# Cross-attention followed by a top-two mixture-of-experts feed-forward block

A Trainium2 kernel in raw Bass, and a series of changes to it. Each change is traced through the code, then its result is given.

The kernel handles 1024 tokens as two halves of 512. It normalises, attends over 64-token sequences, adds the residual, normalises again and routes each token to two of eight experts beside a shared feed-forward path. Each engine runs its own instruction stream: the tensor engine fills the eight PSUM banks, the scalar and vector engines evacuate them, GpSimd does the weights' low-part splits and running sums, and the sync and scalar engines issue the loads. The expert loop takes two experts per trip with step number `s = 4 * i + 2 * p + h`, where `p` selects one of two weight buffers and `h` the token half. All ordering between engines comes from semaphores, and in the expert loop their counts are expressed in `s`, `e`, `i` and `p`. The first three pairs run in a hardware loop on each compute engine and the last pair is written out after it.

## The inputs

The reference program's inputs, by name, type and shape:

~~~text
x: float32 [16, 64, 128]
ctx_1024: float32 [16, 64, 128]
L0_xattn_Wq: float32 [128, 128]
L0_xattn_bq: float32 [128]
L0_xattn_Wk: float32 [128, 128]
L0_xattn_bk: float32 [128]
L0_xattn_Wv: float32 [128, 128]
L0_xattn_bv: float32 [128]
L0_ffn_gate_w: float32 [8, 128]
L0_ffn_w1: float32 [8, 128, 128]
L0_ffn_b1: float32 [8, 128]
L0_ffn_w2: float32 [8, 128, 128]
L0_ffn_b2: float32 [8, 128]
L0_ffn_w3: float32 [8, 128, 128]
L0_ffn_b3: float32 [8, 128]
L0_ffn_sw1: float32 [256, 128]
L0_ffn_sw2: float32 [256, 128]
L0_ffn_sw3: float32 [128, 256]
~~~

## The kernel

This version passes the check below.

~~~python
from contextlib import ExitStack
import concourse.bass as bass
from concourse import mybir
F32 = mybir.dt.float32
F32R = mybir.dt.float32r
BF16 = mybir.dt.bfloat16
ALU = mybir.AluOpType
ACT = mybir.ActivationFunctionType
AX_X = mybir.AxisListType.X
P = 128
EPS = 1e-5
DMA = 16
COL_BQ, COL_BK = 0, 1
PARTS, PART_ROWS = 3, 32
def xattn_moe_ffn_kernel(nc, x, ctx_t, wq, wk, wv, cols, bv, gate_t, sw12_t, sw3_t,
                         w13_t, w2_t, b3_rows, ident, onehots, rank_weight, out_t):
    T = ctx_t.shape[1]
    NT = T // P
    G = 2
    HALF = T // G
    TH = NT // G
    S = 64
    E = w2_t.shape[0]
    C = sw3_t.shape[0]
    PAIRS = E // 2
    SCALE = 1.0 / float(P) ** 0.5
    assert P == 128 and HALF == 512 and C == 2 and E == 8
    with ExitStack() as ctx:
        def sb(name, shape, dt=F32):
            return ctx.enter_context(nc.sbuf_tensor(name, shape, dt))
        def sem(name):
            return ctx.enter_context(nc.semaphore(name))
        x_sb = sb("x_sb", [P, NT, P])
        ctx_sb = sb("ctx_sb", [P, T])
        wq_sb, wk_sb, wv_sb = sb("wq_sb", [P, P]), sb("wk_sb", [P, P]), sb("wv_sb", [P, P])
        cols_sb = sb("cols_sb", [P, 2])
        bv_sb = sb("bv_sb", [P, P])
        gate_sb = sb("gate_sb", [P, E])
        sw12_sb = sb("sw12_sb", [P, 2 * C, P])
        sw3_sb = sb("sw3_sb", [P, C, P])
        b3_sb = sb("b3_sb", [P, P])
        ident_sb = sb("ident_sb", [P, P])
        onehots_sb = sb("onehots_sb", [P, 2 * E])
        rank_sb = sb("rank_sb", [P, E])
        ident_bf = sb("ident_bf", [P, P], BF16)
        stats = sb("stats", [P, 2, NT, 6])
        mean_var = sb("mean_var", [P, 2, NT, 2])
        var_eps = sb("var_eps", [P, 2, NT])
        rstd = sb("rstd", [P, 2, NT])
        minus_half = sb("minus_half", [P, NT])
        xn1 = sb("xn1", [P, NT, P])
        xn1_t = sb("xn1_t", [P, T])
        q_t, k_t = sb("q_t", [P, T]), sb("k_t", [P, T])
        v_sb = sb("v_sb", [P, NT, P])
        x_bv = sb("x_bv", [P, NT, P])
        score_max = sb("score_max", [P, NT])
        shifted = sb("shifted", [P, NT, S])
        probs = sb("probs", [P, NT, P])
        probs_t = sb("probs_t", [P, NT, P])
        prob_sum = sb("prob_sum", [P, NT])
        prob_rsum = sb("prob_rsum", [P, NT])
        x2 = sb("x2", [P, NT, P])
        xn2 = sb("xn2", [P, NT, P])
        x2_t = sb("x2_t", [P, T])
        xn2_t = sb("xn2_t", [P, T])
        small = {n: sb("route_" + n, [P, NT, E]) for n in (
            "shifted", "exp", "score", "eq", "key", "first", "rest", "second", "mask", "masked", "r1", "r2")}
        per_tile = {n: sb("route_" + n, [P, NT]) for n in (
            "lmax", "sum", "rsum", "max1", "key1", "max2", "key2")}
        route = sb("route", [P, NT, P], BF16)
        route_t = sb("route_t", [P, T], BF16)
        pick_score = sb("pick_score", [P, E, P], BF16)
        pick_b3 = sb("pick_b3", [P, E, P], BF16)
        b3_part = sb("b3_part", [P, P], BF16)
        b3_q1 = sb("b3_q1", [P, P], BF16)
        b3_r1 = sb("b3_r1", [P, P])
        b3_q2 = sb("b3_q2", [P, P], BF16)
        b3_r2 = sb("b3_r2", [P, P])
        gate_act = sb("gate_act", [P, C, HALF])
        gated = sb("gated", [P, C, HALF])
        z_t = sb("z_t", [P, T])
        y_t = sb("y_t", [P, T])
        w13_raw = [sb(f"w13_raw{p}", [P, 2, P]) for p in range(2)]
        w13_hi = [sb(f"w13_hi{p}", [P, 2, P], F32R) for p in range(2)]
        w13_lo = [sb(f"w13_lo{p}", [P, 2, P], F32R) for p in range(2)]
        w2_sb = [sb(f"w2_sb{p}", [P, P + 2]) for p in range(2)]
        xs = [sb(f"xs{h}", [P, HALF]) for h in range(G)]
        xs_hi = [sb(f"xs_hi{h}", [P, HALF], F32R) for h in range(G)]
        xs_lo = [sb(f"xs_lo{h}", [P, HALF], F32R) for h in range(G)]
        hidden = [sb(f"hidden{h}", [P, HALF]) for h in range(G)]
        x3 = [sb(f"x3{h}", [P, HALF]) for h in range(G)]
        prod = [sb(f"prod{h}", [P, HALF]) for h in range(G)]
        bank = [ctx.enter_context(nc.psum_tensor(f"bank{i}", [P, 512], F32)) for i in range(8)]
        ps_k = ps_q = ps_x2t = ps_z = ps_a1 = [bank[0], bank[1]]
        ps_v = ps_av = ps_a3 = [bank[2], bank[3]]
        ps_xn1t = ps_pt = ps_xn2t = ps_a2 = [bank[4], bank[5]]
        ps_scores = ps_bcast = [bank[6], bank[7]]
        ps_logits = bank[7][:, 0:NT * E].rearrange("p (t e) -> p t e", e=E)
        ps_route_t = bank[7][:, :].bitcast(BF16)
        ps_gate = lambda g, c: bank[g] if c == 0 else bank[6]
        ps_up = lambda g, c: bank[2 + g] if c == 0 else bank[4 + g]
        ld = {n: sem("ld_" + n) for n in (
            "x0", "x1", "ctx0", "ctx1", "wq", "wk", "wv", "cols", "bv", "gate", "sw12", "sw3",
            "b3", "ident", "onehots", "rank")}
        ld_w13 = [sem(f"ld_w13_{p}") for p in range(2)]
        ld_w2 = [sem(f"ld_w2_{p}") for p in range(2)]
        stored = sem("stored")
        (kt_mm, v_mm, xn1t_mm, q_mm, scores_mm, pt_mm, av_mm, x2t_mm, xn2t_mm, logits_mm,
         gate_mm, up_mm, route_mm, bcast_mm, a1_mm, a3_mm, a2_mm) = (sem(n) for n in (
            "kt_mm", "v_mm", "xn1t_mm", "q_mm", "scores_mm", "pt_mm", "av_mm", "x2t_mm", "xn2t_mm", "logits_mm",
            "gate_mm", "up_mm", "route_mm", "bcast_mm", "a1_mm", "a3_mm", "a2_mm"))
        (kt_out, v_out, xn1t_out, q_out, exps, pt_out, x2t_out, xn2t_out, route_exp, silus,
         route_out, x3_out, xs_hi_out, w_hi_out, picks_score, ident_cast) = (sem(n) for n in (
            "kt_out", "v_out", "xn1t_out", "q_out", "exps", "pt_out", "x2t_out", "xn2t_out", "route_exp", "silus",
            "route_out", "x3_out", "xs_hi_out", "w_hi_out", "picks_score", "ident_cast"))
        (stat_dve, var_ready, xn1_ready, smax_ready, shift_ready, psum_ready, rsum_ready, x2_ready, xn2_ready,
         route_step, route_shift, route_rows, gated_ready, xs_out, xs_lo_out, prod_out) = (sem(n) for n in (
            "stat_dve", "var_ready", "xn1_ready", "smax_ready", "shift_ready", "psum_ready", "rsum_ready", "x2_ready",
            "xn2_ready", "route_step", "route_shift", "route_rows", "gated_ready", "xs_out", "xs_lo_out", "prod_out"))
        (consts_ready, zeros_ready, var_eps_out, rstd_out, xbv_out, b3_step, pick_b3_ready, w_lo_out, y_out) = (
            sem(n) for n in (
                "consts_ready", "zeros_ready", "var_eps_out", "rstd_out", "xbv_out", "b3_step", "pick_b3_ready",
                "w_lo_out", "y_out"))
        tok = lambda g: slice(g * HALF, (g + 1) * HALF)
        tile = lambda t: slice(t * P, (t + 1) * P)
        tiles = lambda g: slice(g * TH, (g + 1) * TH)
        in_half = lambda t: slice((t % TH) * P, (t % TH + 1) * P)
        x_rows = x.rearrange("(t p) d -> p t d", p=P)
        block = ctx.enter_context(nc.Block())
        @block.sync
        def _(sp):
            sp.dma_start(x_sb[:, tiles(0), :], x_rows[:, tiles(0), :]).then_inc(ld["x0"], DMA)
            sp.dma_start(wk_sb[:], wk).then_inc(ld["wk"], DMA)
            sp.dma_start(ctx_sb[:, tok(0)], ctx_t[:, tok(0)]).then_inc(ld["ctx0"], DMA)
            sp.dma_start(x_sb[:, tiles(1), :], x_rows[:, tiles(1), :]).then_inc(ld["x1"], DMA)
            sp.dma_start(ctx_sb[:, tok(1)], ctx_t[:, tok(1)]).then_inc(ld["ctx1"], DMA)
            sp.dma_start(b3_sb[:], b3_rows).then_inc(ld["b3"], DMA)
            sp.dma_start(gate_sb[:], gate_t).then_inc(ld["gate"], DMA)
            sp.dma_start(rank_sb[:], rank_weight.partition_broadcast(P)).then_inc(ld["rank"], DMA)
            sp.dma_start(sw12_sb[:], sw12_t).then_inc(ld["sw12"], DMA)
            sp.dma_start(sw3_sb[:], sw3_t.rearrange("c h d -> h c d")).then_inc(ld["sw3"], DMA)
            for p in range(2):
                sp.dma_start(w13_raw[p][:], w13_t[p]).then_inc(ld_w13[p], DMA)
                sp.dma_start(w2_sb[p][:], w2_t[p]).then_inc(ld_w2[p], DMA)
            with sp.Fori(0, PAIRS - 1) as i:
                for p in range(2):
                    sp.wait_ge(w_lo_out, 2 * i + p + 1)
                    sp.dma_start(w13_raw[p][:], w13_t[bass.ds(2 * i + p + 2, 1)].rearrange("o d c h -> (o d) c h")
                                 ).then_inc(ld_w13[p], DMA)
                    sp.wait_ge(prod_out, G + 4 * i + 2 * p + 2)
                    sp.dma_start(w2_sb[p][:], w2_t[bass.ds(2 * i + p + 2, 1)].rearrange("o h d -> (o h) d")
                                 ).then_inc(ld_w2[p], DMA)
            for h in range(G):
                sp.wait_ge(y_out, G + 2 * (E - 1) + h + 1)
                sp.dma_start(out_t[:, tok(h)], y_t[:, tok(h)]).then_inc(stored, DMA)
            sp.wait_ge(stored, DMA * G)
        @block.gpsimd
        def _(pool):
            nc.gpsimd.memset(minus_half[:], -0.5).then_inc(consts_ready, 1)
            nc.gpsimd.memset(probs[:], 0.0).then_inc(zeros_ready, 1)
            nc.gpsimd.memset(route[:], 0.0).then_inc(zeros_ready, 1)
            def rsqrt_var(norm, g):
                pool.wait_ge(var_ready, G * norm + g + 1)
                nc.gpsimd.tensor_scalar(var_eps[:, norm, tiles(g)], mean_var[:, norm, tiles(g), 1], EPS, None,
                                        ALU.add).then_inc(var_eps_out, 1)
                pool.wait_ge(var_eps_out, G * norm + g + 1)
                pool.wait_ge(consts_ready, 1)
                nc.gpsimd.tensor_tensor(rstd[:, norm, tiles(g)], var_eps[:, norm, tiles(g)], minus_half[:, tiles(g)],
                                        ALU.pow).then_inc(rstd_out, 1)
            rsqrt_var(0, 0)
            rsqrt_var(0, 1)
            pool.wait_ge(ld["bv"], DMA)
            for g in range(G):
                pool.wait_ge(ld[f"x{g}"], DMA)
                nc.gpsimd.tensor_tensor(x_bv[:, tiles(g), :], x_sb[:, tiles(g), :],
                                        bv_sb[:, :].unsqueeze(1).to_broadcast([P, TH, P]), ALU.add
                                        ).then_inc(xbv_out, 1)
            pool.wait_ge(ld["b3"], DMA)
            nc.gpsimd.tensor_copy(b3_q1[:], b3_sb[:]).then_inc(b3_step, 1)
            pool.wait_ge(b3_step, 1)
            nc.gpsimd.tensor_tensor(b3_r1[:], b3_sb[:], b3_q1[:], ALU.subtract).then_inc(b3_step, 1)
            pool.wait_ge(b3_step, 2)
            nc.gpsimd.tensor_copy(b3_q2[:], b3_r1[:]).then_inc(b3_step, 1)
            pool.wait_ge(b3_step, 3)
            nc.gpsimd.tensor_tensor(b3_r2[:], b3_r1[:], b3_q2[:], ALU.subtract).then_inc(b3_step, 1)
            pool.wait_ge(b3_step, 4)
            nc.gpsimd.tensor_copy(b3_part[:], b3_r2[:]).then_inc(b3_step, 1)
            pool.wait_ge(b3_step, 5)
            nc.gpsimd.tensor_copy(b3_part[0:PART_ROWS, :], b3_q1[0:PART_ROWS, :]).then_inc(b3_step, 1)
            nc.gpsimd.tensor_copy(b3_part[PART_ROWS:2 * PART_ROWS, :], b3_q2[PART_ROWS:2 * PART_ROWS, :]
                                  ).then_inc(b3_step, 1)
            pool.wait_ge(b3_step, 7)
            pool.wait_ge(ld["onehots"], DMA)
            nc.gpsimd.tensor_tensor(pick_b3[:], b3_part[:, :].unsqueeze(1).to_broadcast([P, E, P]),
                                    onehots_sb[:, E:2 * E].unsqueeze(2).to_broadcast([P, E, P]), ALU.mult
                                    ).then_inc(pick_b3_ready, 1)
            rsqrt_var(1, 0)
            rsqrt_var(1, 1)
            def split_low(e, p, i):
                pool.wait_ge(w_hi_out, e + 1)
                nc.gpsimd.tensor_tensor(w13_lo[p][:], w13_raw[p][:], w13_hi[p][:].bitcast(F32), ALU.subtract
                                        ).then_inc(w_lo_out, 1)
            split_low(0, 0, 0)
            for g in range(G):
                pool.wait_ge(prod_out, g + 1)
                pool.wait_ge(x2t_out, g + 1)
                nc.gpsimd.tensor_tensor(y_t[:, tok(g)], x2_t[:, tok(g)], z_t[:, tok(g)], ALU.add).then_inc(y_out, 1)
            def add_pair(i, last):
                for p in range(2):
                    for h in range(G):
                        s = 4 * i + 2 * p + h
                        if h == 1 and not (last and p == 1):
                            split_low(2 * i + p + 1, 1 - p, i)
                        pool.wait_ge(prod_out, G + s + 1)
                        pool.wait_ge(y_out, s + 1)
                        nc.gpsimd.tensor_tensor(y_t[:, tok(h)], y_t[:, tok(h)], prod[h][:], ALU.add
                                                ).then_inc(y_out, 1)
            with pool.Fori(0, PAIRS - 1) as i:
                add_pair(i, False)
            add_pair(PAIRS - 1, True)
        @block.scalar
        def _(act):
            act.dma_start(ident_sb[:], ident).then_inc(ld["ident"], DMA)
            act.dma_start(cols_sb[:], cols).then_inc(ld["cols"], DMA)
            act.dma_start(wv_sb[:], wv).then_inc(ld["wv"], DMA)
            act.dma_start(wq_sb[:], wq).then_inc(ld["wq"], DMA)
            act.dma_start(bv_sb[:], bv.partition_broadcast(P)).then_inc(ld["bv"], DMA)
            act.dma_start(onehots_sb[:], onehots).then_inc(ld["onehots"], DMA)
            act.wait_ge(ld["ident"], DMA)
            nc.scalar.activation(ident_bf[:], ident_sb[:], ACT.Copy).then_inc(ident_cast, 1)
            act.wait_ge(ld["cols"], DMA)
            def evac_k(g):
                act.wait_ge(kt_mm, g + 1)
                nc.scalar.activation(k_t[:, tok(g)], ps_k[g][:], ACT.Identity, bias=cols_sb[:, COL_BK:COL_BK + 1]
                                     ).then_inc(kt_out, 1)
            def evac_v(g):
                act.wait_ge(v_mm, g + 1)
                nc.scalar.activation(v_sb[:, tiles(g), :], ps_v[g][:].rearrange("p (t d) -> p t d", d=P), ACT.Copy
                                     ).then_inc(v_out, 1)
            def evac_xn1t(g):
                act.wait_ge(xn1t_mm, g + 1)
                nc.scalar.activation(xn1_t[:, tok(g)], ps_xn1t[g][:], ACT.Copy).then_inc(xn1t_out, 1)
            def evac_q(g):
                act.wait_ge(q_mm, g + 1)
                nc.scalar.activation(q_t[:, tok(g)], ps_q[g][:], ACT.Identity, bias=cols_sb[:, COL_BQ:COL_BQ + 1]
                                     ).then_inc(q_out, 1)
            evac_k(0)
            evac_v(0)
            evac_k(1)
            evac_xn1t(0)
            evac_v(1)
            evac_q(0)
            evac_xn1t(1)
            evac_q(1)
            act.wait_ge(ld["onehots"], DMA)
            nc.scalar.activation(pick_score[:], onehots_sb[:, 0:E].unsqueeze(2).to_broadcast([P, E, P]), ACT.Copy
                                 ).then_inc(picks_score, 1)
            act.wait_ge(zeros_ready, 1)
            for g in range(G):
                act.wait_ge(shift_ready, g + 1)
                for b in range(2):
                    rows = slice(b * S, (b + 1) * S)
                    nc.scalar.activation(probs[rows, tiles(g), rows], shifted[rows, tiles(g), :], ACT.Exp,
                                         scale=SCALE).then_inc(exps, 1)
            for g in range(G):
                act.wait_ge(pt_mm, g + 1)
                nc.scalar.activation(probs_t[:, tiles(g), :], ps_pt[g][:].rearrange("p (t d) -> p t d", d=P), ACT.Copy
                                     ).then_inc(pt_out, 1)
            for g in range(G):
                act.wait_ge(xn2t_mm, g + 1)
                nc.scalar.activation(xn2_t[:, tok(g)], ps_xn2t[g][:], ACT.Copy).then_inc(xn2t_out, 1)
                act.wait_ge(x2t_mm, g + 1)
                nc.scalar.activation(x2_t[:, tok(g)], ps_x2t[g][:], ACT.Copy).then_inc(x2t_out, 1)
            act.wait_ge(route_shift, 1)
            nc.scalar.activation(small["exp"][:], small["shifted"][:], ACT.Exp).then_inc(route_exp, 1)
            def split_high(e, p, loads):
                act.wait_ge(ld_w13[p], loads)
                nc.scalar.activation(w13_hi[p][:], w13_raw[p][:], ACT.Copy).then_inc(w_hi_out, 1)
            def shared_silu(g, c):
                act.wait_ge(gate_mm, C * g + c + 1)
                if g >= 1:
                    act.wait_ge(gated_ready, C * (g - 1) + c + 1)
                nc.scalar.activation(gate_act[:, c, :], ps_gate(g, c)[:], ACT.Silu).then_inc(silus, 1)
            shared_silu(0, 0)
            shared_silu(0, 1)
            split_high(0, 0, DMA)
            shared_silu(1, 0)
            act.wait_ge(route_mm, 1)
            nc.scalar.activation(route_t[:], ps_route_t, ACT.Copy).then_inc(route_out, 1)
            shared_silu(1, 1)
            def round_xs(s, h):
                act.wait_ge(xs_out, s + 1)
                nc.scalar.activation(xs_hi[h][:], xs[h][:], ACT.Copy).then_inc(xs_hi_out, 1)
            round_xs(0, 0)
            round_xs(1, 1)
            def expert_pair(i, last):
                for p in range(2):
                    e = 2 * i + p
                    for h in range(G):
                        s = 4 * i + 2 * p + h
                        if h == 0:
                            act.wait_ge(ld_w2[p], DMA * (i + 1))
                        act.wait_ge(a1_mm, s + 1)
                        act.wait_ge(a2_mm, s + 1)
                        nc.scalar.activation(hidden[h][:], ps_a1[h][:], ACT.Silu,
                                             bias=w2_sb[p][:, P:P + 1]).then_inc(silus, 1)
                        act.wait_ge(a3_mm, s + 1)
                        act.wait_ge(prod_out, s + 1)
                        nc.scalar.activation(x3[h][:], ps_a3[h][:], ACT.Copy).then_inc(x3_out, 1)
                        if h == 0 and not (last and p == 1):
                            act.wait_ge(a3_mm, 2 * e)
                            split_high(e + 1, 1 - p, DMA * (i + 1 + p))
                        if not (last and p == 1):
                            round_xs(s + 2, h)
            with act.Fori(0, PAIRS - 1) as i:
                expert_pair(i, False)
            expert_pair(PAIRS - 1, True)
        @block.vector
        def _(dve):
            def stats_of(norm, t, src):
                nc.vector.bn_stats(stats[:, norm, t, :], src[:, t, :]).then_inc(stat_dve, 1)
            def aggregate(norm, t):
                dve.wait_ge(stat_dve, norm * NT + t + 1)
                ins = nc.vector.bn_aggr(mean_var[:, norm, t, :], stats[:, norm, t, :])
                if t % TH == TH - 1:
                    ins.then_inc(var_ready, 1)
            def normalise(norm, t, src, dst, ready):
                nc.vector.tensor_scalar(dst[:, t, :], src[:, t, :], mean_var[:, norm, t, 0:1],
                                        rstd[:, norm, t:t + 1], ALU.subtract, ALU.mult).then_inc(ready, 1)
            for g in range(G):
                dve.wait_ge(ld[f"x{g}"], DMA)
                for t in range(g * TH, (g + 1) * TH):
                    stats_of(0, t, x_sb)
                for t in range(g * TH, (g + 1) * TH):
                    aggregate(0, t)
            for g in range(G):
                dve.wait_ge(rstd_out, g + 1)
                for t in range(g * TH, (g + 1) * TH):
                    normalise(0, t, x_sb, xn1, xn1_ready)
            for g in range(G):
                scores = ps_scores[g][:, 0:TH * S].rearrange("p (t k) -> p t k", k=S)
                dve.wait_ge(scores_mm, g + 1)
                nc.vector.reduce_max(score_max[:, tiles(g)], scores, AX_X).then_inc(smax_ready, 1)
                dve.wait_ge(smax_ready, g + 1)
                nc.vector.tensor_tensor(shifted[:, tiles(g), :], scores,
                                        score_max[:, tiles(g)].unsqueeze(2).to_broadcast([P, TH, S]),
                                        ALU.subtract).then_inc(shift_ready, 1)
            for g in range(G):
                for b in range(2):
                    rows = slice(b * S, (b + 1) * S)
                    dve.wait_ge(exps, 2 * g + b + 1)
                    nc.vector.reduce_sum(prob_sum[rows, tiles(g)], probs[rows, tiles(g), rows], AX_X
                                         ).then_inc(psum_ready, 1)
                dve.wait_ge(psum_ready, 2 * g + 2)
                nc.vector.reciprocal(prob_rsum[:, tiles(g)], prob_sum[:, tiles(g)]).then_inc(rsum_ready, 1)
            def x2_half(g):
                dve.wait_ge(rsum_ready, g + 1)
                dve.wait_ge(xbv_out, g + 1)
                dve.wait_ge(av_mm, g + 1)
                for t in range(g * TH, (g + 1) * TH):
                    nc.vector.scalar_tensor_tensor(out=x2[:, t, :], in0=ps_av[g][:, in_half(t)],
                                                   scalar=prob_rsum[:, t:t + 1], in1=x_bv[:, t, :],
                                                   op0=ALU.mult, op1=ALU.add).then_inc(x2_ready, 1)
                for t in range(g * TH, (g + 1) * TH):
                    dve.wait_ge(x2_ready, t + 1)
                    stats_of(1, t, x2)
                for t in range(g * TH, (g + 1) * TH):
                    aggregate(1, t)
            def xn2_half(g):
                dve.wait_ge(rstd_out, G + g + 1)
                for t in range(g * TH, (g + 1) * TH):
                    normalise(1, t, x2, xn2, xn2_ready)
            x2_half(0)
            x2_half(1)
            xn2_half(0)
            xn2_half(1)
            steps = [0]
            def step(ins):
                steps[0] += 1
                ins.then_inc(route_step, 1)
                dve.wait_ge(route_step, steps[0])
            def over_experts(a):
                return a[:, :].unsqueeze(2).to_broadcast([P, NT, E])
            ranks = rank_sb[:, :].unsqueeze(1).to_broadcast([P, NT, E])
            dve.wait_ge(logits_mm, NT)
            step(nc.vector.reduce_max(per_tile["lmax"][:], ps_logits, AX_X))
            nc.vector.tensor_tensor(small["shifted"][:], ps_logits, over_experts(per_tile["lmax"]), ALU.subtract
                                    ).then_inc(route_shift, 1)
            dve.wait_ge(route_exp, 1)
            step(nc.vector.reduce_sum(per_tile["sum"][:], small["exp"][:], AX_X))
            step(nc.vector.reciprocal(per_tile["rsum"][:], per_tile["sum"][:]))
            step(nc.vector.tensor_tensor(small["score"][:], small["exp"][:], over_experts(per_tile["rsum"]), ALU.mult))
            dve.wait_ge(ld["rank"], DMA)
            def largest(src, top, key, hot):
                step(nc.vector.reduce_max(top[:], src[:], AX_X))
                step(nc.vector.tensor_tensor(small["eq"][:], src[:], over_experts(top), ALU.is_equal))
                step(nc.vector.tensor_tensor(small["key"][:], small["eq"][:], ranks, ALU.mult))
                step(nc.vector.reduce_max(key[:], small["key"][:], AX_X))
                step(nc.vector.tensor_tensor(hot[:], small["key"][:], over_experts(key), ALU.is_equal))
            largest(small["score"], per_tile["max1"], per_tile["key1"], small["first"])
            step(nc.vector.scalar_tensor_tensor(out=small["rest"][:], in0=small["first"][:], scalar=-2.0,
                                                in1=small["score"][:], op0=ALU.mult, op1=ALU.add))
            largest(small["rest"], per_tile["max2"], per_tile["key2"], small["second"])
            step(nc.vector.tensor_tensor(small["mask"][:], small["first"][:], small["second"][:], ALU.add))
            step(nc.vector.tensor_tensor(small["masked"][:], small["score"][:], small["mask"][:], ALU.mult))
            dve.wait_ge(zeros_ready, 2)
            def part(p, c):
                return route[:, :, PART_ROWS * p + E * c:PART_ROWS * p + E * (c + 1)]
            step(nc.vector.tensor_copy(part(0, 0), small["masked"][:]))
            step(nc.vector.tensor_tensor(small["r1"][:], small["masked"][:], part(0, 0), ALU.subtract))
            step(nc.vector.tensor_copy(part(1, 0), small["r1"][:]))
            nc.vector.tensor_tensor(part(2, 0), small["r1"][:], part(1, 0), ALU.subtract).then_inc(route_rows, 1)
            nc.vector.tensor_copy(route[:, :, :].rearrange("p t (q c) -> p t q c", c=PART_ROWS)[
                :, :, 0:PARTS, E:2 * E], small["mask"][:, :, :].unsqueeze(2).to_broadcast([P, NT, PARTS, E])
                ).then_inc(route_rows, 1)
            def shared_product(g, c):
                n = C * g + c
                dve.wait_ge(silus, n + 1)
                dve.wait_ge(up_mm, n + 1)
                if g >= 1:
                    dve.wait_ge(a2_mm, g)
                nc.vector.tensor_tensor(gated[:, c, :], gate_act[:, c, :], ps_up(g, c)[:], ALU.mult
                                        ).then_inc(gated_ready, 1)
            def evac_z(g):
                dve.wait_ge(a2_mm, g + 1)
                nc.vector.tensor_copy(z_t[:, tok(g)], ps_z[g][:]).then_inc(prod_out, 1)
            def scale_tokens(s, h):
                dve.wait_ge(bcast_mm, s + 1)
                nc.vector.tensor_tensor(xs[h][:], xn2_t[:, tok(h)], ps_bcast[h][:], ALU.mult).then_inc(xs_out, 1)
            def split_xs(s, h):
                dve.wait_ge(xs_hi_out, s + 1)
                nc.vector.tensor_tensor(xs_lo[h][:], xs[h][:], xs_hi[h][:].bitcast(F32), ALU.subtract
                                        ).then_inc(xs_lo_out, 1)
            shared_product(0, 0)
            shared_product(0, 1)
            evac_z(0)
            shared_product(1, 0)
            shared_product(1, 1)
            dve.wait_ge(xn2t_out, G)
            scale_tokens(0, 0)
            scale_tokens(1, 1)
            split_xs(0, 0)
            evac_z(1)
            def expert_pair(i, last):
                for p in range(2):
                    e = 2 * i + p
                    for h in range(G):
                        s = 4 * i + 2 * p + h
                        if not (last and p == 1 and h == 1):
                            dve.wait_ge(a3_mm, s)
                            split_xs(s + 1, 1 - h)
                        if not (last and p == 1):
                            scale_tokens(s + 2, h)
                        if h == 0:
                            dve.wait_ge(ld_w2[p], DMA * (i + 1))
                        dve.wait_ge(a2_mm, G + s + 1)
                        dve.wait_ge(x3_out, s + 1)
                        dve.wait_ge(y_out, s + 1)
                        nc.vector.scalar_tensor_tensor(out=prod[h][:], in0=ps_a2[h][:],
                                                       scalar=w2_sb[p][:, P + 1:P + 2], in1=x3[h][:],
                                                       op0=ALU.add, op1=ALU.mult).then_inc(prod_out, 1)
            with dve.Fori(0, PAIRS - 1) as i:
                expert_pair(i, False)
            expert_pair(PAIRS - 1, True)
        @block.tensor
        def _(pe):
            def mm(out, lhs_t, rhs, start=True, stop=True):
                return nc.tensor.matmul(out, lhs_t, rhs, start=start, stop=stop)
            pe.wait_ge(ld["wk"], DMA)
            for g in range(G):
                pe.wait_ge(ld[f"ctx{g}"], DMA)
                mm(ps_k[g][:], wk_sb[:], ctx_sb[:, tok(g)]).then_inc(kt_mm, 1)
                if g == 0:
                    pe.wait_ge(ld["wv"], DMA)
                for t in range(g * TH, (g + 1) * TH):
                    last = mm(ps_v[g][:, in_half(t)], ctx_sb[:, tile(t)], wv_sb[:])
                last.then_inc(v_mm, 1)
            pe.wait_ge(ld["ident"], DMA)
            pe.wait_ge(ld["wq"], DMA)
            def transposes(g, src, ready, base, dst, done):
                for t in range(g * TH, (g + 1) * TH):
                    pe.wait_ge(ready, base + t + 1)
                    last = nc.tensor.transpose(dst[g][:, in_half(t)], src[:, t, :], ident_sb[:])
                last.then_inc(done, 1)
            for g in range(G):
                transposes(g, xn1, xn1_ready, 0, ps_xn1t, xn1t_mm)
                pe.wait_ge(xn1t_out, g + 1)
                pe.wait_ge(kt_out, g + 1)
                mm(ps_q[g][:], wq_sb[:], xn1_t[:, tok(g)]).then_inc(q_mm, 1)
            for g in range(G):
                pe.wait_ge(q_out, g + 1)
                for t in range(g * TH, (g + 1) * TH):
                    for b in range(2):
                        seq = slice(t * P + b * S, t * P + (b + 1) * S)
                        last = mm(ps_scores[g][b * S:(b + 1) * S, (t % TH) * S:(t % TH + 1) * S],
                                  q_t[:, seq], k_t[:, seq])
                last.then_inc(scores_mm, 1)
            for g in range(G):
                pe.wait_ge(exps, 2 * g + 2)
                for t in range(g * TH, (g + 1) * TH):
                    last = nc.tensor.transpose(ps_pt[g][:, in_half(t)], probs[:, t, :], ident_sb[:])
                last.then_inc(pt_mm, 1)
            for g in range(G):
                pe.wait_ge(pt_out, g + 1)
                pe.wait_ge(v_out, g + 1)
                for t in range(g * TH, (g + 1) * TH):
                    last = mm(ps_av[g][:, in_half(t)], probs_t[:, t, :], v_sb[:, t, :])
                last.then_inc(av_mm, 1)
            def logits(g):
                pe.wait_ge(xn2t_out, g + 1)
                if g == 0:
                    pe.wait_ge(shift_ready, G)
                    pe.wait_ge(ld["gate"], DMA)
                for t in range(g * TH, (g + 1) * TH):
                    mm(ps_logits[:, t, :], xn2_t[:, tile(t)], gate_sb[:]).then_inc(logits_mm, 1)
            def shared_up(g, c):
                mm(ps_gate(g, c)[:], sw12_sb[:, c, :], xn2_t[:, tok(g)]).then_inc(gate_mm, 1)
                mm(ps_up(g, c)[:], sw12_sb[:, C + c, :], xn2_t[:, tok(g)]).then_inc(up_mm, 1)
            def shared_down(g):
                for c in range(C):
                    pe.wait_ge(gated_ready, C * g + c + 1)
                    last = mm(ps_z[g][:], sw3_sb[:, c, :], gated[:, c, :], start=(c == 0), stop=(c == C - 1))
                last.then_inc(a2_mm, 1)
            def broadcast(e, s, h):
                mm(ps_bcast[h][:], pick_score[:, bass.ds(e, 1), :].rearrange("p o d -> p (o d)"),
                   route_t[:, tok(h)]).then_inc(bcast_mm, 1)
            for g in range(G):
                transposes(g, xn2, xn2_ready, 0, ps_xn2t, xn2t_mm)
                transposes(g, x2, x2_ready, 0, ps_x2t, x2t_mm)
            logits(0)
            logits(1)
            pe.wait_ge(ld["sw12"], DMA)
            pe.wait_ge(x2t_out, G)
            shared_up(0, 0)
            shared_up(0, 1)
            pe.wait_ge(ld["sw3"], DMA)
            pe.wait_ge(silus, 2)
            shared_up(1, 0)
            shared_up(1, 1)
            pe.wait_ge(route_rows, 2)
            pe.wait_ge(ident_cast, 1)
            for t in range(NT):
                last = nc.tensor.transpose(ps_route_t[:, tile(t)], route[:, t, :], ident_bf[:])
            last.then_inc(route_mm, 1)
            shared_down(0)
            pe.wait_ge(route_out, 1)
            pe.wait_ge(picks_score, 1)
            pe.wait_ge(silus, 2 * C)
            broadcast(0, 0, 0)
            broadcast(0, 1, 1)
            shared_down(1)
            pe.wait_ge(pick_b3_ready, 1)
            def split_product(out, w, hi, lo, w_lo, stop):
                mm(out, w, hi, start=True, stop=False)
                mm(out, w, lo, start=False, stop=False)
                return mm(out, w_lo, hi, start=False, stop=stop)
            def expert_pair(i, last):
                for p in range(2):
                    e = 2 * i + p
                    for h in range(G):
                        s = 4 * i + 2 * p + h
                        if h == 0:
                            pe.wait_ge(w_lo_out, e + 1)
                        pe.wait_ge(xs_lo_out, s + 1)
                        pe.wait_ge(silus, C * G + s - 1)
                        pe.wait_ge(prod_out, s + 1)
                        split_product(ps_a1[h][:], w13_hi[p][:, 0, :], xs_hi[h][:], xs_lo[h][:], w13_lo[p][:, 0, :],
                                      True).then_inc(a1_mm, 1)
                        if not (last and p == 1):
                            pe.wait_ge(xs_out, s + 1)
                            broadcast(e + 1, s + 2, h)
                        split_product(ps_a3[h][:], w13_hi[p][:, 1, :], xs_hi[h][:], xs_lo[h][:], w13_lo[p][:, 1, :],
                                      False)
                        mm(ps_a3[h][:], pick_b3[:, bass.ds(e, 1), :].rearrange("p o d -> p (o d)"),
                           route_t[:, tok(h)], start=False, stop=True).then_inc(a3_mm, 1)
                        if h == 0:
                            pe.wait_ge(ld_w2[p], DMA * (i + 1))
                        pe.wait_ge(silus, C * G + s + 1)
                        mm(ps_a2[h][:], w2_sb[p][:, 0:P], hidden[h][:]).then_inc(a2_mm, 1)
            with pe.Fori(0, PAIRS - 1) as i:
                expert_pair(i, False)
            expert_pair(PAIRS - 1, True)
def kernel(x, ctx_1024, L0_xattn_Wq, L0_xattn_bq, L0_xattn_Wk, L0_xattn_bk, L0_xattn_Wv, L0_xattn_bv,
           L0_ffn_gate_w, L0_ffn_w1, L0_ffn_b1, L0_ffn_w2, L0_ffn_b2, L0_ffn_w3, L0_ffn_b3,
           L0_ffn_sw1, L0_ffn_sw2, L0_ffn_sw3):
    import numpy as np
    import concourse.bacc as bacc
    from concourse import mybir as _mybir
    from concourse.bass_utils import run_bass_kernel_spmd as run
    a = np.asarray
    batch, seq, d = x.shape
    experts = L0_ffn_w1.shape[0]
    chunks = L0_ffn_sw1.shape[0] // P
    b3_rows = np.zeros((P, d), a(L0_ffn_b3).dtype)
    for p in range(PARTS):
        b3_rows[PART_ROWS * p + experts:PART_ROWS * p + 2 * experts] = a(L0_ffn_b3)
    sw12 = np.concatenate([a(L0_ffn_sw1).reshape(chunks, P, d), a(L0_ffn_sw2).reshape(chunks, P, d)])
    onehots = np.zeros((P, 2 * experts), np.float32)
    for p in range(PARTS):
        for c in range(2 * experts):
            onehots[PART_ROWS * p + c, c] = 1.0
    arrays = {
        "x": a(x).reshape(batch * seq, d),
        "ctx_t": a(ctx_1024).reshape(batch * seq, d).T,
        "wq": a(L0_xattn_Wq), "wk": a(L0_xattn_Wk), "wv": a(L0_xattn_Wv),
        "cols": np.stack([a(L0_xattn_bq), a(L0_xattn_bk)], axis=1),
        "bv": a(L0_xattn_bv),
        "gate_t": a(L0_ffn_gate_w).T,
        "sw12_t": sw12.transpose(2, 0, 1),
        "sw3_t": a(L0_ffn_sw3).T.reshape(chunks, P, d),
        "w13_t": np.stack([a(L0_ffn_w1).transpose(0, 2, 1), a(L0_ffn_w3).transpose(0, 2, 1)], axis=2),
        "w2_t": np.concatenate([a(L0_ffn_w2).transpose(0, 2, 1), a(L0_ffn_b1)[:, :, None], a(L0_ffn_b2)[:, :, None]],
                               axis=2),
        "b3_rows": b3_rows,
        "ident": np.eye(P, dtype=np.float32),
        "onehots": onehots,
        "rank_weight": np.arange(experts, 0, -1).astype(np.float32),
    }
    nc = bacc.Bacc("TRN2", target_bir_lowering=False, num_devices=1)
    feeds, args = {}, []
    for name, value in arrays.items():
        value = np.ascontiguousarray(value)
        feeds[f"in_{name}"] = value
        args.append(nc.dram_tensor(f"in_{name}", value.shape, _mybir.dt.from_np(value.dtype),
                                   kind="ExternalInput").ap())
    args.append(nc.dram_tensor("out_t", (d, batch * seq), _mybir.dt.float32, kind="ExternalOutput").ap())
    xattn_moe_ffn_kernel(nc, *args)
    r = run(nc, [feeds], core_ids=[0])
    return np.ascontiguousarray(r.results[0]["out_t"].T).reshape(batch, seq, d)
~~~

## The check

Each version is built for the chip and then run in the instruction-level simulator with its race detector on. The run must end, and the outputs must be finite and agree with the reference within bounds. A version can fail by a data race (a PSUM bank conflict among them), a semaphore race, a deadlock, NaN or inf, wrong values, a read of memory that it has not written, or a refusal by the build. The simulator fills memory that was never written with NaN and refuses most reads of bytes that still belong to an earlier tile.

## Change 1, to the kernel above

~~~diff
--- before.py
+++ after.py
@@ -451,8 +451,6 @@
                             split_xs(s + 1, 1 - h)
                         if not (last and p == 1):
                             scale_tokens(s + 2, h)
-                        if h == 0:
-                            dve.wait_ge(ld_w2[p], DMA * (i + 1))
                         dve.wait_ge(a2_mm, G + s + 1)
                         dve.wait_ge(x3_out, s + 1)
                         dve.wait_ge(y_out, s + 1)
~~~

The vector engine's `expert_pair` no longer waits on `ld_w2[p]` before forming `prod[h]`. Two things are to be checked: whether the remaining waits on `a2_mm` and `x3_out` place the load of `w2_sb[p]` before the read of its column `P + 1`, and whether that column stays in place until both of the expert's `prod[h]` steps have read it.

On the tensor engine `pe.wait_ge(ld_w2[p], DMA * (i + 1))` stands at `h == 0`, ahead of `mm(ps_a2[h][:], w2_sb[p][:, 0:P], hidden[h][:])`. One transfer fills all `P + 2` columns and adds 16, and only one load into a given buffer is in flight at a time. The two `shared_down` calls bring `a2_mm` to 2, so the matmul of step `s` brings it to `G + s + 1`, which is the vector engine's wait. That matmul is issued after the load wait, and the `h == 1` matmul stands later in the same stream. `x3_out` carries the same order, because the scalar engine waits on `ld_w2[p]` before `hidden[h]` and `x3[h]`. The load therefore precedes the read.

The reload waits on `sp.wait_ge(prod_out, G + 4 * i + 2 * p + 2)`. The two `evac_z` calls give 2, and steps `4i + 2p` and `4i + 2p + 1` bring the count to exactly that value. Both reads of column `P + 1` are finished before the buffer is overwritten.

Verdict: it passes the check.

Result: the version passed the check.

## Change 2, on top of change 1

~~~diff
--- before.py
+++ after.py
@@ -147,7 +147,7 @@
                     sp.wait_ge(w_lo_out, 2 * i + p + 1)
                     sp.dma_start(w13_raw[p][:], w13_t[bass.ds(2 * i + p + 2, 1)].rearrange("o d c h -> (o d) c h")
                                  ).then_inc(ld_w13[p], DMA)
-                    sp.wait_ge(prod_out, G + 4 * i + 2 * p + 2)
+                    sp.wait_ge(a2_mm, G + 4 * i + 2 * p + 2)
                     sp.dma_start(w2_sb[p][:], w2_t[bass.ds(2 * i + p + 2, 1)].rearrange("o h d -> (o h) d")
                                  ).then_inc(ld_w2[p], DMA)
             for h in range(G):
@@ -298,8 +298,6 @@
                     e = 2 * i + p
                     for h in range(G):
                         s = 4 * i + 2 * p + h
-                        if h == 0:
-                            act.wait_ge(ld_w2[p], DMA * (i + 1))
                         act.wait_ge(a1_mm, s + 1)
                         act.wait_ge(a2_mm, s + 1)
                         nc.scalar.activation(hidden[h][:], ps_a1[h][:], ACT.Silu,
@@ -451,6 +449,8 @@
                             split_xs(s + 1, 1 - h)
                         if not (last and p == 1):
                             scale_tokens(s + 2, h)
+                        if h == 0:
+                            dve.wait_ge(ld_w2[p], DMA * (i + 1))
                         dve.wait_ge(a2_mm, G + s + 1)
                         dve.wait_ge(x3_out, s + 1)
                         dve.wait_ge(y_out, s + 1)
~~~

The reload of `w2_sb[p]` now waits on `a2_mm` instead of `prod_out`, the scalar engine drops its `ld_w2[p]` wait, and the vector engine regains its own. Two things are to be checked: whether the load of `w2_sb[p]` precedes the bias read for `hidden[h]`, and whether the reload follows the vector engine's last read of column `P + 1`.

The scalar engine reads `bias=w2_sb[p][:, P:P + 1]` after `act.wait_ge(a1_mm, s + 1)` and `act.wait_ge(a2_mm, s + 1)`. At step 0 both counts are 1. `a2_mm` at 1 comes from `shared_down(0)`, before the expert loop. `a1_mm` at 1 comes from the first `split_product`, which the tensor engine issues after waits on `w_lo_out`, `xs_lo_out`, `silus` and `prod_out`. Its `pe.wait_ge(ld_w2[p], DMA * (i + 1))` comes later, just before the `ps_a2[h]` matmul. The vector engine's wait comes before `prod[0]`, which follows `hidden[0]`. Nothing the scalar engine has observed includes `ld_w2[0]` at 16, so the bias read of `w2_sb[0]` can overlap the load.

The reload holds a second fault. `a2_mm` at `G + 4 * i + 2 * p + 2` counts matmuls, while `prod[h]` reads column `P + 1` after its matmul. The first reload needs `a2_mm` at 4, hence `hidden` of steps 0 and 1, so the unordered bias read of step 0 is met earlier.

Verdict: it fails with a data race.

Result: the version failed with a data race.

~~~text
RaceCondition: Single-core race (core 0)
READ(w2_sb0) without proper synchronization with prior op WRITE(w2_sb0) that updates ld_w2_0 to 16, but this READ only waited on ld_w2_0 >= 0. The prior op is SDMA packets on HWDGE queue of SP (qSPDynamicHW) engines 0,1,2,3,4,5,6,7,8,9,10,11,12,13,14,15 (#11 on engine 0).
Prior Instruction I-63 :  SP DMACopy out=[dt.float32@w2_sb0_set:[[130, 128], [1, 130]]] in=[dt.float32@in_w2_t_set:[[130, 128], [1, 130]]] queue=qSPDynamicHW mode=Copy oob_is_err=True cce_op=AluOpType.bypass single_packet=False ant_dge_precooked=True  update:S[ld_w2_0]+=16
[cut]
~~~

## Change 3, to the kernel above

~~~diff
--- before.py
+++ after.py
@@ -308,7 +308,7 @@
                         act.wait_ge(prod_out, s + 1)
                         nc.scalar.activation(x3[h][:], ps_a3[h][:], ACT.Copy).then_inc(x3_out, 1)
                         if h == 0 and not (last and p == 1):
-                            act.wait_ge(a3_mm, 2 * e)
+                            act.wait_ge(a2_mm, G + 2 * e)
                             split_high(e + 1, 1 - p, DMA * (i + 1 + p))
                         if not (last and p == 1):
                             round_xs(s + 2, h)
@@ -447,7 +447,7 @@
                     for h in range(G):
                         s = 4 * i + 2 * p + h
                         if not (last and p == 1 and h == 1):
-                            dve.wait_ge(a3_mm, s)
+                            dve.wait_ge(a2_mm, G + s)
                             split_xs(s + 1, 1 - h)
                         if not (last and p == 1):
                             scale_tokens(s + 2, h)
~~~

Before `split_high` and `split_xs` in the expert loop, waits on `a3_mm` become waits on `a2_mm` with its count raised by `G`. Two things are to be checked: whether each new count is reachable without work queued behind the wait, and whether it implies that the matmuls reading the old `w13_hi[1 - p]` and `xs_lo[1 - h]` have finished.

The two `shared_down` calls bring `a2_mm` to 2, and step `s` brings it to `G + s + 1`. For `e > 0` the scalar wait at `G + 2 * e` therefore needs the `ps_a2` matmul of step `2e - 1`, whose `hidden` was issued one step earlier; for `e = 0` it needs only the 2 from `shared_down`. At step `2e` the scalar engine has already passed `act.wait_ge(a1_mm, s + 1)`, a matmul that the tensor engine issues after that `ps_a2` one. The vector wait at `G + s` repeats what it awaited before `prod` of step `s - 1`. At `s = 0` it repeats `evac_z(1)`'s count of 2. Neither wait needs work queued behind it.

Within a step the tensor engine issues the `ps_a1` products, the `ps_a3` products and then `ps_a2`. The Trainium skill's TensorE page states that matmuls start and complete in program order. For `e > 0`, `G + 2 * e` thus covers steps `2e - 2` and `2e - 1`, whose matmuls use the old `w13_hi[1 - p]`; GpSimd's read of it in `split_low` is finished before them, because the tensor engine waits on `w_lo_out`. `G + s` covers step `s - 1`, the last user of `xs_lo[1 - h]`. Both buffers are free when rewritten.

Verdict: it passes the check.

Result: the version passed the check.

## Change 4, to the kernel above

~~~diff
--- before.py
+++ after.py
@@ -308,7 +308,7 @@
                         act.wait_ge(prod_out, s + 1)
                         nc.scalar.activation(x3[h][:], ps_a3[h][:], ACT.Copy).then_inc(x3_out, 1)
                         if h == 0 and not (last and p == 1):
-                            act.wait_ge(a3_mm, 2 * e)
+                            act.wait_ge(a2_mm, G + 2 * e)
                             split_high(e + 1, 1 - p, DMA * (i + 1 + p))
                         if not (last and p == 1):
                             round_xs(s + 2, h)
~~~

The scalar engine's wait before `split_high(e + 1, ...)` changes from `a3_mm` at `2 * e` to `a2_mm` at `G + 2 * e`. Two things are to be checked: whether that `a2_mm` count is reached without anything the scalar engine issues after the wait, and whether it implies that every matmul reading the previous contents of `w13_hi[1 - p]` has finished.

`a2_mm` stands at 2 after both `shared_down` calls and at `G + s + 1` after step `s`. The wait sits in step `s = 2e`, so `G + 2 * e` is the count after the `ps_a2` matmul of step `2e - 1`. That matmul needs `silus` at `C * G + 2e`, and the `hidden` activation supplying it was issued in the scalar engine's previous step. In the current step the scalar engine has already passed `act.wait_ge(a1_mm, s + 1)` for a product that the tensor engine issues after that matmul. For `e = 0` the count is 2, reached before the expert loop. Nothing behind the wait is needed.

The old `w13_hi[1 - p]` belongs to expert `e - 1`, used in steps `2e - 2` and `2e - 1` by the products into `ps_a1[h]` and `ps_a3[h]`. Each step issues these ahead of its `ps_a2` matmul, and by the Trainium skill's TensorE page matmuls complete in program order. All those reads are finished at `G + 2 * e`, and so is GpSimd's read in `split_low`, which the tensor engine awaits on `w_lo_out` before those steps. For `e = 0`, `w13_hi[1]` has no earlier contents. `split_high` overwrites nothing in use.

Verdict: it passes the check.

Result: the version passed the check.

## Change 5, to the kernel above

~~~diff
--- before.py
+++ after.py
@@ -504,8 +504,7 @@
                 pe.wait_ge(pt_out, g + 1)
                 pe.wait_ge(v_out, g + 1)
                 for t in range(g * TH, (g + 1) * TH):
-                    last = mm(ps_av[g][:, in_half(t)], probs_t[:, t, :], v_sb[:, t, :])
-                last.then_inc(av_mm, 1)
+                    mm(ps_av[g][:, in_half(t)], probs_t[:, t, :], v_sb[:, t, :]).then_inc(av_mm, 1)
             def logits(g):
                 pe.wait_ge(xn2t_out, g + 1)
                 if g == 0:
~~~

Each matmul into `ps_av[g]` now increments `av_mm`, where before only the last of each half did. Two things are to be checked: whether `av_mm` at `g + 1` in `x2_half` means that all tiles of `ps_av[g]` are written before they are read, and whether the count awaited for the second half cannot be met by the first half's matmuls alone.

`ps_av[0]` is `bank[2]`, and its 512 fp32 columns are one whole PSUM bank holding four 128-column tiles. For `g = 0` the tensor engine issues four matmuls into it with no wait between them, and each now adds 1 to `av_mm`. In `x2_half(0)` the line `dve.wait_ge(av_mm, g + 1)` asks for 1, which the first of the four supplies. The waits on `rsum_ready` and `xbv_out` concern `prob_rsum` and `x_bv` and do not order these matmuls.

The first `scalar_tensor_tensor` then reads `bank[2]` on all 128 partitions while the other three matmuls may still be writing that bank on the same partitions. The columns differ, but the Trainium skill's PSUM page gives a collision for any two engines on one bank and quadrant at once, disjoint columns included. This is a fault on the chip too.

For `g = 1` the wait asks for 2, which the second matmul of the first half satisfies, so `bank[3]` may be read before its own matmuls. That second fault comes later, since `x2_half(0)` precedes `x2_half(1)`.

Verdict: it fails with a data race.

Result: the version failed with a data race.

~~~text
PsumBankConflict: PSUM bank conflict (core 0): DVE READ(bank2) and the earlier PE WRITE(bank2) both use PSUM bank 2, partitions 0-31, and nothing orders them: the earlier instruction is PE instruction #48 and engine DVE is only synchronized with PE instructions through #45. Two engines may not access one 2048-byte PSUM bank within the same 32-partition quadrant at the same time, reads included and whether or not their bytes overlap (here partitions 0-127 on PE and 0-127 on DVE): the bank is one single-ported RAM per partition and the hardware does not arbitrate. On trn2 the NEFF runs to completion and NRT reports TRAINIUM_NC_ERROR_TYPE_PSUM_COLLISION (NRT_EXEC_COMPLETED_WITH_ERR, code 1004), a colliding read can return corrupted data and a colliding Activation or DVE write is mostly dropped; measured for every pairing of a PE write, an Activation read or write and a DVE read or write in one block, clean across quadrants and across banks. Order the two with a semaphore wait, or put them on different banks. (neuron-cc's scheduler fences such pairs, in a pass concourse does not run; Tile serializes the accesses to each PSUM bank.)
[cut]
~~~

## Change 6, to the kernel above

~~~diff
--- before.py
+++ after.py
@@ -147,7 +147,7 @@
                     sp.wait_ge(w_lo_out, 2 * i + p + 1)
                     sp.dma_start(w13_raw[p][:], w13_t[bass.ds(2 * i + p + 2, 1)].rearrange("o d c h -> (o d) c h")
                                  ).then_inc(ld_w13[p], DMA)
-                    sp.wait_ge(prod_out, G + 4 * i + 2 * p + 2)
+                    sp.wait_ge(a2_mm, G + 4 * i + 2 * p + 2)
                     sp.dma_start(w2_sb[p][:], w2_t[bass.ds(2 * i + p + 2, 1)].rearrange("o h d -> (o h) d")
                                  ).then_inc(ld_w2[p], DMA)
             for h in range(G):
~~~

The sync engine's reload of `w2_sb[p]` now waits on `a2_mm` instead of `prod_out`, at the same count. Two things are to be checked: whether the scalar engine's bias reads of column `P` for `hidden[h]` are finished at that count, and whether the vector engine's reads of column `P + 1` for `prod[h]` are finished before the reload writes.

`a2_mm` reaches `G + s + 1` with the `ps_a2` matmul of step `s`, so `G + 4 * i + 2 * p + 2` marks the matmul of step `4i + 2p + 1`, the expert's second half. Before each such matmul the tensor engine passes `pe.wait_ge(silus, C * G + s + 1)`, which counts `hidden[h]` of that step. Both bias reads of column `P` are therefore finished at this count.

The vector engine reads `w2_sb[p][:, P + 1:P + 2]` for `prod[h]` only after `dve.wait_ge(a2_mm, G + s + 1)`, and its finish is signalled on `prod_out`. For the first reload, `p = 0` and `i = 0`, the sync engine waits for `a2_mm` at 4. The matmul of step 1 needs `prod_out` only at 2, which the two `evac_z` calls supply, so it can finish while `prod[0]` of step 0 is still reading. The reload of `w2_sb[0]` may then overwrite column `P + 1` under that read. `prod[1]` of step 1 is equally unordered, but `prod[0]` comes first in the vector stream.

Verdict: it fails with a data race.

Result: the version failed with a data race.

~~~text
RaceCondition: Single-core race (core 0)
WRITE(w2_sb0) without proper synchronization with prior op READ(w2_sb0) which is DVE instruction #101, but this WRITE is only synchronized with DVE instructions through #100. The current op is SDMA packets on HWDGE queue of SP (qSPDynamicHW) engines 0,1,2,3,4,5,6,7,8,9,10,11,12,13,14,15 (#15 on engine 0).
Prior Instruction I-617 : DVE TensorScalarPtr wait:S[y_out]>=R[DVE_tmp_613] out=[dt.float32@prod0_set:[[512, 128], [1, 512]]] in=[dt.float32@bank4_set:[[512, 128], [1, 512]], dt.float32@w2_sb0_set+129:[[130, 128], [1, 1]], dt.float32@x30_set:[[512, 128], [1, 512]]] op0=AluOpType.add reverse0=False op1=AluOpType.mult reverse1=False apply_transpose=False is_tensor_scalar_addr=False is_scalar_tensor_tensor=True is_tensor_tensor_scan=False negate_second_output=False  update:S[prod_out]++1
[cut]
~~~
